# A change to a kernel

A Trainium2 kernel in raw Bass. Each change is traced through the code before it is run; then its result is given, and at the end why.

## The inputs

From the reference program:

~~~python
kernel_name = 'mk_audio_tower_d2_tok_audfeat1024_r4_02861c'
~~~

The reference program's inputs, by name, type and shape:

~~~text
x: float32 [4, 128, 750]
L0_tok_W: float32 [256, 128]
L0_tok_b: float32 [256]
L0_attn_Wq: float32 [256, 256]
L0_attn_bq: float32 [256]
L0_attn_Wk: float32 [256, 256]
L0_attn_bk: float32 [256]
L0_attn_Wv: float32 [256, 256]
L0_attn_bv: float32 [256]
L0_attn_Wo: float32 [256, 256]
L0_attn_bo: float32 [256]
L0_ffn_w_router: float32 [256, 8]
L0_ffn_fc1_w: float32 [8, 256, 512]
L0_ffn_fc2_w: float32 [8, 256, 256]
L0_ffn_gate_w: float32 [256, 512]
L0_ffn_up_w: float32 [256, 512]
L0_ffn_down_w: float32 [512, 256]
L1_attn_Wq: float32 [512, 256]
L1_attn_Wkv_down: float32 [64, 256]
L1_attn_Wk_up: float32 [512, 64]
L1_attn_Wv_up: float32 [512, 64]
L1_attn_Wo: float32 [256, 512]
L1_ffn_W_fc: float32 [1024, 256]
L1_ffn_ln_w: float32 [1024]
L1_ffn_ln_b: float32 [1024]
L1_ffn_W_proj: float32 [256, 1024]
~~~

## The kernel

This version passes the check below. Parts that the changes do not touch are left out, as marked.

~~~python
from contextlib import ExitStack
import numpy as np
import concourse.bass as bass
from concourse import mybir
F32 = mybir.dt.float32
F32R = mybir.dt.float32r
I32 = mybir.dt.int32
U32 = mybir.dt.uint32
ALU = mybir.AluOpType
ACT = mybir.ActivationFunctionType
AX = mybir.AxisListType
B, C, T, D = 4, 128, 750, 256
TT = 125
NT = T // TT
NG = B * NT
KD = D // 128
E, I, ISH = 8, 256, 512
SLOT = 128
NSLOT = (2 * B * T - E) // SLOT + E
LH, HD, LAT = 8, 64, 64
PAIRS = LH // 2
FH = 1024
FB = FH // 128
BANK = 512
HALF = T // 2
GT = 3 * TT
NGR = NG // 3
GAMMA_EPS = 1e-6
HEAD_STEPS = 2 * NT
STEPS = PAIRS * HEAD_STEPS
ALPHA = 0.1
LN_EPS = 1e-5
MASKED = -1.0e30
RSQRT_SEED = 0x5F3759DF
NEWTON = 3
LN_CHAIN = 3 + 3 * NEWTON
def build(nc, a, out, stop="F"):
    with ExitStack() as ctx:
        def sb(name, shape, dt=F32):
            return ctx.enter_context(nc.sbuf_tensor(name, shape, dt))
        def sem(name):
            return ctx.enter_context(nc.semaphore(name))
        KB = 60 * 1024
# ... lines 44 to 47 left out
        def lay(start, *tensors):
            handles = []
            for name, shape, dt in tensors:
                handles.append(nc.alloc_sbuf_tensor_at(name, [128, *shape], dt, offset=start))
                start += (4 * int(np.prod(shape)) + 31) // 32 * 32
            return handles + [start]
# ... lines 54 to 128 left out
        before = sb("before", [128, TT])
# ... lines 130 to 155 left out
        xs_dram = nc.dram_tensor("xs_dram", [NSLOT * SLOT, D], F32, kind="Internal").ap()
        ys_dram = nc.dram_tensor("ys_dram", [NSLOT * SLOT, D], F32, kind="Internal").ap()
        PS = ctx.enter_context(nc.psum_tensor("PS", [128, 8 * BANK], F32))
        def bank(i, lo=0, hi=BANK, p0=0, p1=128):
            return PS[p0:p1, i * BANK + lo:i * BANK + hi]
# ... lines 161 to 188 left out
        bias_split, bias_mm, b_out_ready, h_biased2 = sem("bias_split"), sem("bias_mm"), sem("b_out_ready"), sem("h_biased2")
        lnx_seq, fx_ready, fx_turned, x_hi_ready, x_split = (sem("lnx_seq"), sem("fx_ready"), sem("fx_turned"),
                                                             sem("x_hi_ready"), sem("x_split"))
        fc_mm, gelu_ready, lnf_seq, norm_ready = sem("fc_mm"), sem("gelu_ready"), sem("lnf_seq"), sem("norm_ready")
        n_turned, n_hi_ready, n_split, proj_mm, h_out = (sem("n_turned"), sem("n_hi_ready"), sem("n_split"),
# ... lines 194 to 201 left out
        PROJECT_AT = {HEAD_STEPS * p + i + 1: (p, i) for p in range(PAIRS) for i in range(NT)}
        QUERY_AT = {7: (1, 0), 8: (1, 1), 11: (2, 0), 12: (2, 1), 21: (3, 0), 23: (3, 1), 36: (4, 0), 43: (4, 1)}
        TURN_AT = {31: 0, 32: 2, 33: 4}
        KEYS_AT = {34: 0, 35: 1}
        VALUES_AT = 44
        STATS_AT, CHAIN_AT, NORM_AT = (10, 11, 19), range(21, 21 + LN_CHAIN // 2), (27, 28, 29)
        CUTS = ((0, HALF), (HALF, T))
        BANKS = ((0, BANK), (BANK, T))
        passed = {"dve": sem("dve_passed"), "pool": sem("pool_passed")}
        passes = {"dve": 0, "pool": 0}
        def wait_apart(eng, name, s, value, times):
            eng.wait_ge(s, value)
            eng.sem_inc(passed[name], 1)
            passes[name] += times
        def rsqrt(dve, var, y, e, t, seq, at, steps=None):
            for k in range(LN_CHAIN) if steps is None else steps:
                if k and steps is None:
                    dve.wait_ge(seq, at + k)
                if k == 0:
# ... lines 221 to 229 left out
                else:
                    op = dve.scalar_tensor_tensor(y, t, 1.5, y, ALU.subtract, ALU.mult, reverse0=True)
                op.then_inc(seq, 1)
        LN_CALL = 2 * NT + LN_CHAIN
        R_CALL = 2 * NT + 3
        LNX_CALL = 6 + LN_CHAIN
        LNF_CALL = 9 + LN_CHAIN + 1
# ... lines 237 to 250 left out
        def _(sp):
            sp.dma_start(x_in[:, :, :], a["x"].rearrange("b c t -> c b t")).then_inc(x_loaded, 16)
            sp.dma_start(w_tok[:, :], a["tok_wT"]).then_inc(wA_loaded, 16)
            sp.dma_start(b_tok[0:TT, :], a["tok_b"].partition_broadcast(TT)).then_inc(wA_loaded, 16)
            for w, n in ((wq0, "wq0"), (wk0, "wk0"), (wv0, "wv0"), (wo0, "wo0")):
                sp.dma_start(w[:, :, :], a[n]).then_inc(wA_loaded, 16)
            sp.dma_start(bq0[:, :], a["bq0"]).then_inc(wA_loaded, 16)
            sp.dma_start(bk0[:, :], a["bk0"]).then_inc(wA_loaded, 16)
            sp.dma_start(bv0[0:TT, :], a["bv0"].partition_broadcast(TT)).then_inc(wA_loaded, 16)
            sp.dma_start(bo0[0:TT, :], a["bo0"].partition_broadcast(TT)).then_inc(wA_loaded, 16)
            sp.dma_start(router[:, :, :], a["router"]).then_inc(wM_loaded, 16)
            for w, n in ((gate, "gate"), (up, "up"), (down, "down")):
                sp.dma_start(w[:, :, :], a[n]).then_inc(wM_loaded, 16)
            sp.dma_start(fc1[:, :, :, :], a["fc1"]).then_inc(wM_loaded, 16)
            sp.dma_start(fc2[:, :, :, :], a["fc2"]).then_inc(wM_loaded, 16)
            sp.dma_start(wf_raw[:, :], a["wfcT"].rearrange("p k n -> p (k n)")).then_inc(wF_loaded, 16)
            sp.dma_start(wp_raw[:, :], a["wprojT"].rearrange("p k n -> p (k n)")).then_inc(wF_loaded, 16)
            sp.dma_start(ln_w[:, :], a["ln_w"]).then_inc(wF_loaded, 16)
            sp.dma_start(ln_b[:, :], a["ln_b"]).then_inc(wF_loaded, 16)
            sp.wait_ge(consts_m, 8)
            for j in range(NSLOT):
                sp.dma_start(xs_dram[j * SLOT:(j + 1) * SLOT, :], zeros[:, :]).then_inc(zeroed, 16)
            def load(j, p):
                sp.dma_start(xg[:, p, :], xs_dram[bass.ds(j * SLOT, SLOT), :]).then_inc(xg_loaded[p], 16)
            if stop != "A":
                sp.wait_ge(scattered, 16 * 2 * NG)
                sp.wait_ge(down_mm, NG)
                if stop not in "AM":
                    for w, n in ((wq1, "wq1"), (wk_up, "wk_up"), (wo1, "wo1")):
                        sp.dma_start(w[0:HD, :, :], a[n]).then_inc(wC_loaded, 16)
                    for o in range(2):
                        sp.dma_start(wv_up[0:HD, :, o * LAT:(o + 1) * LAT], a["wv_up"]).then_inc(wC_loaded, 16)
                for j in range(2):
                    load(j, j)
                with sp.Fori(1, NSLOT // 2) as i:
                    for p in range(2):
                        sp.wait_ge(xg_turned, 2 * i + p - 1)
                        load(2 * i + p, p)
            if stop not in "AM":
                sp.wait_ge(fc2_mm, NSLOT)
                for o in range(2):
                    sp.dma_start(w_kv[:, :, o * LAT:(o + 1) * LAT], a["wkvdT"]).then_inc(wC_loaded, 16)
            if stop == "F":
                with sp.Fori(0, NGR) as g:
                    sp.wait_ge(h_out, 3 * g + 3)
                    sp.dma_start(out.rearrange("b (t p) d -> p (b t) d", p=TT)[:, bass.ds(3 * g, 3), :],
                                 h[0:TT, bass.ds(3 * g, 3), :]).then_inc(stored, 16)
                sp.wait_ge(stored, 16 * NGR)
            if stop == "C":
                sp.wait_ge(h_lat, NT * (PAIRS * B + 1))
                sp.dma_start(out.rearrange("b (t p) d -> p (b t) d", p=TT), h[0:TT, 0:NG, :]).then_inc(stored, 16)
                sp.wait_ge(stored, 16)
            if stop in "AM":
                sp.wait_ge(h_attn if stop == "A" else h_moe, NG if stop == "A" else 2 * NG)
                sp.dma_start(out.rearrange("b (t p) d -> p (b t) d", p=TT), h[0:TT, 0:NG, :]).then_inc(stored, 16)
                sp.wait_ge(stored, 16)
        WA = 10 * 16
        @block.gpsimd
        def _(pool):
# ... lines 310 to 319 left out
            pool.iota(iota_e[:, :], pattern=[[1, E]], base=0, channel_multiplier=0,
                      allow_small_or_imprecise_dtypes=True).then_inc(consts_m, 1)
            pool.iota(iota_j[:, :], pattern=[[1, NSLOT]], base=0, channel_multiplier=0,
                      allow_small_or_imprecise_dtypes=True).then_inc(consts_m, 1)
            pool.iota(iota_c[:, :], pattern=[[SLOT, NG]], base=0, channel_multiplier=0,
                      allow_small_or_imprecise_dtypes=True).then_inc(consts_m, 1)
            pool.wait_ge(consts_m, 6)
            pool.memset(restart[:, :, 0:1], 0.0).then_inc(consts_m, 1)
# ... lines 328 to 369 left out
            def pick(b, n):
                pool.wait_ge(q_mm, 2 * (PAIRS * b + n + 1))
                pool.tensor_copy(w_qp[:, :, :], w_qk[:, (n + 1) % PAIRS, :, :]).then_inc(w_picked, 1)
# ... lines 373 to 400 left out
        def _(dve):
# ... lines 402 to 419 left out
            def dve_tok(b, t, at):
                dve.wait_ge(tok_mm, NT * b + t + 1)
                dve.tensor_tensor(h[0:TT, b * NT + t, :], bank(at, 0, D, 0, TT), b_tok[0:TT, :], ALU.add)\
                    .then_inc(h_tok, 1)
# ... lines 424 to 428 left out
            with dve.Fori(0, B) as b:
# ... lines 430 to 433 left out
                def dve_scores(i):
# ... lines 435 to 439 left out
                    dve.tensor_reduce(negmax[0:TT, i % 2:i % 2 + 1], bank(s, 0, n, 0, TT), AX.X, ALU.max,
                                      negate=True).then_inc(max_ready, 1)
                def dve_pT(i):
                    dve.wait_ge(p_turned, NT * b + i + 1)
                    src = bank(4, 0, (i + 1) * 128, 0, TT).rearrange("p (k q) -> p k q", q=128)[:, :, 0:TT]
                    dve.tensor_copy(pT[0:TT, i % 2, 0:i + 1, :], src).then_inc(pT_ready, 1)
                    dve.reciprocal(rinv[0:TT, i % 4:i % 4 + 1], rowsum[0:TT, i % 2:i % 2 + 1]).then_inc(rinv_ready, 1)
                def dve_h(i):
                    dve.wait_ge(wo_mm, NT * b + i + 1)
                    dve.wait_ge(h_biased, NT * b + i + 1)
                    dve.tensor_tensor(h[0:TT, b * NT + i, :], bank(7, D, 2 * D, 0, TT), h[0:TT, b * NT + i, :],
                                      ALU.add).then_inc(h_attn, 1)
# ... lines 452 to 481 left out
            MB = ISH // 128
            def dve_act_s(c, half, m):
                dve.wait_ge(silu_s_ready, MB * c + m + 1)
                dve.tensor_tensor(act_s[:, m, half * HALF:(half + 1) * HALF], silu_s[:, m % 2, :],
                                  bank(2 * (m % 3) + 1, 0, HALF), ALU.mult).then_inc(act_s_ready, 1)
            def dve_h_shared(c, b, half):
                for t in range(3):
                    dve.wait_ge(down_mm, 3 * c + t + 1)
                    hh = h[0:TT, b * NT + half * 3 + t, :]
                    dve.tensor_tensor(hh, bank(6 + t % 2, 0, D, 0, TT), hh, ALU.add).then_inc(h_shared, 1)
# ... lines 492 to 536 left out
            def step(ins):
                steps[0] += 1
                ins.then_inc(rows_step, 1)
                dve.wait_ge(rows_step, steps[0])
# ... lines 541 to 572 left out
            def dve_expert(j, p):
                dve.wait_ge(silu_ready, j + 1)
                dve.tensor_tensor(u[:, p, :], silu[:, p, :], bank(2 + p, I, 2 * I), ALU.mult).then_inc(u_ready, 1)
            def dve_uT(j, p):
                dve.wait_ge(u_turned, j + 1)
                dve.tensor_copy(uT[:, p, :, :], bank(4 + p, 0, KD * SLOT).rearrange("p (k q) -> p k q", k=KD))\
                    .then_inc(uT_ready, 1)
# ... lines 580 to 588 left out
            for c, w in enumerate((wf_raw, wp_raw)):
                dve.tensor_reduce(absum[:, c:c + 1], w[:, :], AX.X, ALU.add, apply_absolute_value=True)\
                    .then_inc(absum_ready, 1)
            dve.wait_ge(gamma_mm, 1)
# ... lines 593 to 620 left out
            def dve_k(b, c):
                lo, hi = CUTS[c]
                dve.wait_ge(kv_hi, 3 * b + c + 1)
                dve.tensor_tensor(k_lo[:, b % 2, lo:hi], bank(7, 0, hi - lo), k_hi[:, b % 2, lo:hi].bitcast(F32),
                                  ALU.subtract).then_inc(kv_ready, 1)
            def dve_v(b):
                dve.wait_ge(kv_hi, 3 * b + 3)
                dve.tensor_tensor(v_st[0:TT, :, LAT:2 * LAT],
                                  bank(7, 0, NT * LAT, 0, TT).rearrange("p (t l) -> p t l", l=LAT),
                                  v_st[0:TT, :, 0:LAT].bitcast(F32), ALU.subtract).then_inc(kv_ready, 1)
            def dve_q(b, p, c):
                lo, hi = CUTS[c]
                dve.wait_ge(q_hi, 4 * (PAIRS * b + p) + 2 * c + 2)
                for n in range(2):
                    own, other = ((0, 64), (64, 128))[::1 - 2 * n]
                    q = q_st[:, 2 * (p % 2) + n, lo:hi]
                    dve.tensor_tensor(q[other[0]:other[1], :], bank(7, 0, hi - lo, own[0], own[1]),
                                      q[own[0]:own[1], :].bitcast(F32), ALU.subtract).then_inc(q_ready, 1)
            def dve_max(g):
                dve.wait_ge(s1_mm, first + g + 1)
                dve.tensor_reduce(negmax[0:TT, g % 2:g % 2 + 1], bank(2 * (g % 2), 0, T, 0, TT), AX.X, ALU.max,
                                  negate=True).then_inc(max1_ready, 1)
            def dve_rinv(g):
                dve.wait_ge(probs1_ready, first + g + 1)
                dve.reciprocal(rinv1[0:TT, g % 2:g % 2 + 1], rowsum[0:TT, g % 2:g % 2 + 1]).then_inc(rinv1_ready, 1)
            def dve_lo(g):
                for c in range(2):
                    dve.wait_ge(p1_hi, 2 * (first + g) + c + 1)
                    src = bank(4 + c, 0, 3 * TT, 0, TT).rearrange("p (k q) -> p k q", q=TT)
                    dve.tensor_tensor(pT1[0:TT, g % 2, 3 * c:3 * c + 3, 1, :], src,
                                      pT1[0:TT, g % 2, 3 * c:3 * c + 3, 0, :].bitcast(F32), ALU.subtract)\
                        .then_inc(p1_ready, 1)
            def dve_o(g):
                t, n = g % NT, g // NT % 2
                dve.wait_ge(pv1_mm, first + g + 1)
                dve.tensor_reduce(o_T[:, n, t * TT:(t + 1) * TT],
                                  bank(6, 0, 2 * TT).rearrange("p (a q) -> p q a", a=2), AX.X, ALU.add)\
                    .then_inc(o_ready, 1)
            def dve_out(slot, b, i, at=7):
                dve.wait_ge(out1_mm, NT * slot + i + 1)
                hh = h[0:TT, b * NT + i, :]
                dve.tensor_tensor(hh, bank(at, 0, D, 0, TT), hh, ALU.add).then_inc(h_lat, 1)
# ... lines 663 to 687 left out
            layernorm(dve, 0, LN_CALL * (2 * B + 2), 1)
            first = 0
            for c in range(2):
                dve_k(0, c)
# ... lines 692 to 702 left out
            with dve.Fori(0, B) as b:
                first = STEPS * b
                for s in range(1, STEPS + 1):
                    dve_max(s + 3)
                    dve_rinv(s + 2)
                    dve_lo(s)
                    dve_o(s - 1)
                    if s in PROJECT_AT:
                        p, i = PROJECT_AT[s]
                        dve_out(PAIRS * b + p, b if p else (b + B - 1) % B, i)
                    dve_ln(b, s)
                    if s in QUERY_AT:
                        p, c = QUERY_AT[s]
                        dve_q(b, p, c)
                    if s in KEYS_AT:
                        dve_k(b + 1, KEYS_AT[s])
                dve_v(b + 1)
            for i in range(NT):
                dve_out(PAIRS * B, B - 1, i, (7, 6)[i % 2])
            dve.wait_ge(h_lat, NT * (PAIRS * B + 1))
            if stop == "C":
                return
            dve.wait_ge(bias_split, 1)
            dve.tensor_tensor(n_lo[:, :, 0:TT], ln_b[:, :].unsqueeze(2).to_broadcast([128, FB, TT]),
                              n_hi[:, :, 0:TT].bitcast(F32), ALU.subtract).then_inc(bias_split, 1)
            dve.wait_ge(bias_mm, 1)
            dve.tensor_copy(b_out[0:TT, :], bank(7, 0, D, 0, TT)).then_inc(b_out_ready, 1)
            def rounds(g):
                return 1 if isinstance(g, int) else NGR // 2 - 1
            def dve_x(g):
                layernorm(dve, 3 * g, LNX_CALL * g, rounds(g), 3, lnx_seq, fx_ready)
            def dve_x_stats(g, f):
                at = LNX_CALL * g
                if f == 0:
                    for t in range(3):
                        dve.bn_stats(bn6[0:TT, t, :], h[0:TT, 3 * g + t, :]).then_inc(lnx_seq, 1)
                else:
                    wait_apart(dve, "dve", lnx_seq, at + 3, rounds(g))
                    for t in range(3):
                        dve.bn_aggr(mv[0:TT, t, :], bn6[0:TT, t, :]).then_inc(lnx_seq, 1)
            def dve_x_norm(g):
                dve.wait_ge(lnx_seq, LNX_CALL * (g + 1))
                for t in range(3):
                    dve.tensor_scalar(xn[0:TT, t, :], h[0:TT, 3 * g + t, :], mv[0:TT, t, 0:1], yr[0:TT, t:t + 1],
                                      ALU.subtract, ALU.mult).then_inc(fx_ready, 1)
            def dve_x_lo(g):
                for k in range(KD):
                    dve.wait_ge(x_hi_ready, KD * g + k + 1)
                    dve.tensor_tensor(x_lo[:, k, :], bank(k, 0, GT), x_hi[:, k, :].bitcast(F32), ALU.subtract)\
                        .then_inc(x_split, 1)
            def dve_bn(g, p, t):
                wait_apart(dve, "dve", gelu_ready, 3 * g + t + 1, rounds(g))
                for c in range(2):
                    dve.bn_stats(bn_f[0:TT, t, c, :], hidden[0:TT, p, t, c * BANK:(c + 1) * BANK]).then_inc(lnf_seq, 1)
            def dve_norm(g, x_too=False):
                at, x_at = LNF_CALL * g, LNX_CALL * (g + 1) + 6
                wait_apart(dve, "dve", lnf_seq, at + 6, rounds(g))
                for t in range(3):
                    dve.bn_aggr(mv_f[0:TT, t, :], bn_f[0:TT, t, :, :].rearrange("p c s -> p (c s)")).then_inc(lnf_seq, 1)
                for k in range(LN_CHAIN):
                    dve.wait_ge(lnf_seq, at + 9 + k)
                    rsqrt(dve, mv_f[0:TT, :, 1], yr_f[0:TT, :], ve_f[0:TT, :], yt_f[0:TT, :], lnf_seq, at + 9, [k])
                    if x_too:
                        dve.wait_ge(lnx_seq, x_at + k)
                        rsqrt(dve, mv[0:TT, 0:3, 1], yr[0:TT, 0:3], ve[0:TT, 0:3], yt[0:TT, 0:3], lnx_seq, x_at, [k])
                dve.wait_ge(lnf_seq, at + 9 + LN_CHAIN)
                dve.scalar_tensor_tensor(nm_f[0:TT, :], mv_f[0:TT, :, 0], -1.0, yr_f[0:TT, :], ALU.mult, ALU.mult)\
                    .then_inc(lnf_seq, 1)
            def dve_n_lo(g, f):
                dve.wait_ge(n_hi_ready, FB * g + f + 1)
                dve.scalar_tensor_tensor(n_lo[:, f, :], bank(f % 2, 0, GT), ln_w[:, f:f + 1],
                                         n_hi[:, f, :].bitcast(F32), ALU.mult, ALU.subtract).then_inc(n_split, 1)
            def dve_out(g, t):
                dve.wait_ge(proj_mm, 3 * g + t + 1)
                dve.wait_ge(h_biased2, 3 * g + t + 1)
                hh = h[0:TT, 3 * g + t, :]
                dve.tensor_tensor(hh, bank(6 + t % 2, 0, D, 0, TT), hh, ALU.add).then_inc(h_out, 1)
            def dve_step(g, p, more=True, more2=True):
                if more:
                    dve_x_lo(g + 1)
                for f in range(FB):
                    dve_n_lo(g, f)
                    if more2 and f < 2:
                        dve_x_stats(g + 2, f)
                    if more and f in (2, 4, 6):
                        dve_bn(g + 1, 1 - p, (f - 2) // 2)
                if more:
                    dve_norm(g + 1, more2)
                if more2:
                    dve_x_norm(g + 2)
                for t in range(3):
                    dve_out(g, t)
            dve_x(0)
            dve_x_lo(0)
            dve_x(1)
            for t in range(3):
                dve_bn(0, 0, t)
            dve_norm(0)
            with dve.Fori(0, NGR // 2 - 1) as i:
                for p in range(2):
                    dve_step(2 * i + p, p)
            dve_step(NGR - 2, 0, True, False)
            dve_step(NGR - 1, 1, False, False)
            dve.wait_ge(passed["dve"], passes["dve"])
        @block.scalar
        def _(act):
            act.wait_ge(const_made, 2)
            act.wait_ge(wA_loaded, WA)
            with act.Fori(0, B) as b:
                for t in range(NT):
                    act.wait_ge(xn_turned, NT * b + t + 1)
                    act.copy(xT[:, :, t * TT:(t + 1) * TT],
                             bank(t, 0, KD * TT).rearrange("p (k q) -> p k q", k=KD)).then_inc(xT_ready, 1)
                for j in range(8):
                    m, half, isk = j // 2 % 2, j % 2, j // 4
                    dst = (kT if isk else qT)[:, m, half * 375:(half + 1) * 375]
                    act.wait_ge(qk_mm, 8 * b + j + 1)
                    act.activation(dst, bank(j, 0, 375), ACT.Identity,
                                   bias=(bk0 if isk else bq0s)[:, m:m + 1], scale=1.0 if isk else 1.0 / 16)\
                        .then_inc(qk_ready, 1)
                def act_exp(i):
                    n, s = (i + 1) * TT, i % 2
                    act.wait_ge(max_ready, NT * b + i + 1)
                    act.activation(probs[0:TT, s, 0:n], bank(2 * s, 0, n, 0, TT), ACT.Exp,
                                   bias=negmax[0:TT, s:s + 1], scale=1.0, accum_out=rowsum[0:TT, s:s + 1])\
                        .then_inc(probs_ready, 1)
                def act_ctx(i):
                    act.wait_ge(pv_mm, NT * b + i + 1)
                    act.wait_ge(rinv_ready, NT * b + i + 1)
                    act.mul(ctxt[0:TT, :], bank(6, 0, D, 0, TT), rinv[0:TT, i % 4:i % 4 + 1]).then_inc(ctx_ready, 1)
                def act_ctxT(i):
                    act.wait_ge(ctx_turned, NT * b + i + 1)
                    act.copy(ctxT[:, :, :], bank(7, 0, KD * TT).rearrange("p (k q) -> p k q", k=KD))\
                        .then_inc(ctxT_ready, 1)
                act_exp(0)
                for i in range(NT + 2):
                    if i + 1 < NT:
                        act_exp(i + 1)
                    if i >= 2:
                        act_ctxT(i - 2)
                    if 1 <= i <= NT:
                        act_ctx(i - 1)
            if stop == "A":
                return
            MB = ISH // 128
            def act_silu_s(c, m):
                act.wait_ge(gu_mm, MB * c + m + 1)
                if m >= 2:
                    act.wait_ge(act_s_ready, MB * c + m - 1)
                act.activation(silu_s[:, m % 2, :], bank(2 * (m % 3), 0, HALF), ACT.Silu).then_inc(silu_s_ready, 1)
            with act.Fori(0, B) as b:
                for t in range(NT):
                    act.wait_ge(xn_turned, NT * b + NG + t + 1)
                    act.copy(xT[:, :, t * TT:(t + 1) * TT],
                             bank(t, 0, KD * TT).rearrange("p (k q) -> p k q", k=KD)).then_inc(xT_ready, 1)
                act_silu_s(b, 0)
                act.wait_ge(xT_ready, NT * b + NG + NT)
                act.copy(xT_late[:, :, bass.ds(b * HALF, HALF)], xT[:, :, HALF:T]).then_inc(x_late, 1)
                for m in range(1, MB):
                    act_silu_s(b, m)
                act.wait_ge(x_late, b + 1)
            act.wait_ge(gap_ready, B)
            act.activation(gap[0:TT, 1, :], gap[0:TT, 0, :], ACT.Exp).then_inc(share_exp, 1)
            with act.Fori(B, 2 * B) as c:
                for m in range(MB):
                    act_silu_s(c, m)
            def act_xgT(j, p):
                act.wait_ge(xg_turned, j + 1)
                act.copy(xgT[:, p, :, :], bank(p, 0, KD * SLOT).rearrange("p (k q) -> p k q", k=KD))\
                    .then_inc(xgT_ready, 1)
            def act_silu(j, p):
                act.wait_ge(fc1_mm, j + 1)
                act.activation(silu[:, p, :], bank(2 + p, 0, I), ACT.Silu).then_inc(silu_ready, 1)
            def act_y(j, p, wait):
                act.wait_ge(fc2_mm, j + 1)
                if wait:
                    act.wait_ge(y_stored[p], 8 * (j - p))
                act.copy(y_out[:, p, :], bank(6 + p, 0, D)).then_inc(y_ready, 1)
            def store_y(j, p):
                act.wait_ge(y_ready, j + 1)
                act.dma_start(ys_dram[bass.ds(j * SLOT, SLOT), :], y_out[:, p, :]).then_inc(y_stored[p], 16)
# ... lines 884 to 887 left out
            act_xgT(2, 0)
            act_y(0, 0, False)
            act_silu(2, 0)
            store_y(0, 0)
            act_xgT(3, 1)
            act_y(1, 1, False)
            act_silu(3, 1)
            store_y(1, 1)
            with act.Fori(2, NSLOT // 2) as i:
                for p in range(2):
                    act_xgT(2 * i + p, p)
                    act_y(2 * i + p - 2, p, True)
                    act_silu(2 * i + p, p)
                    store_y(2 * i + p - 2, p)
            for p in range(2):
                act_y(NSLOT - 2 + p, p, True)
                store_y(NSLOT - 2 + p, p)
            if stop == "M":
# ... lines 906 to 913 left out
            def act_xT1(b, t):
                act.wait_ge(xn_turned, NT * b + 2 * NG + t + 2)
                act.copy(xT[:, :, t * TT:(t + 2) * TT],
                         bank(7, 0, KD * 2 * TT).rearrange("p (k q) -> p k q", k=KD)).then_inc(xT_ready, 2)
            def act_k(b, c):
                lo, hi = CUTS[c]
                act.wait_ge(kv_mm, 3 * b + c + 1)
                act.copy(k_hi[:, b % 2, lo:hi], bank(7, 0, hi - lo)).then_inc(kv_hi, 1)
            def act_v(b):
                act.wait_ge(kv_mm, 3 * b + 3)
                act.copy(v_st[0:TT, :, 0:LAT], bank(7, 0, NT * LAT, 0, TT).rearrange("p (t l) -> p t l", l=LAT))\
                    .then_inc(kv_hi, 1)
            def act_q(b, p, c):
                lo, hi = CUTS[c]
                act.wait_ge(q_mm, 2 * (PAIRS * b + p) + c + 1)
                for n, (p0, p1) in enumerate(((0, 64), (64, 128))):
                    act.copy(q_st[p0:p1, 2 * (p % 2) + n, lo:hi], bank(7, 0, hi - lo, p0, p1)).then_inc(q_hi, 1)
            def act_exp1(g):
                act.wait_ge(max1_ready, first + g + 1)
                act.activation(probs1[0:TT, g % 3, :], bank(2 * (g % 2), 0, T, 0, TT), ACT.Exp,
                               bias=negmax[0:TT, g % 2:g % 2 + 1], scale=1.0,
                               accum_out=rowsum[0:TT, g % 2:g % 2 + 1]).then_inc(probs1_ready, 1)
            def act_scale(g):
                act.wait_ge(rinv1_ready, first + g + 1)
                act.mul(probs1[0:TT, g % 3, :], probs1[0:TT, g % 3, :], rinv1[0:TT, g % 2:g % 2 + 1])\
                    .then_inc(scaled_ready, 1)
            def act_hi(g):
                for c in range(2):
                    act.wait_ge(p1_turned, 2 * (first + g) + c + 1)
                    src = bank(4 + c, 0, 3 * TT, 0, TT).rearrange("p (k q) -> p k q", q=TT)
                    act.copy(pT1[0:TT, g % 2, 3 * c:3 * c + 3, 0, :], src).then_inc(p1_hi, 1)
            for t in range(0, NT, 2):
                act_xT1(0, t)
            first = 0
            for c in range(2):
                act_k(0, c)
            for c in range(2):
                act_q(0, 0, c)
            act_v(0)
            act_exp1(0)
            act_exp1(1)
            act_scale(0)
            act_exp1(2)
            act_scale(1)
            act_hi(0)
            with act.Fori(0, B) as b:
                first = STEPS * b
                for s in range(1, STEPS + 1):
                    act_exp1(s + 2)
                    act_scale(s + 1)
                    act_hi(s)
                    if s in QUERY_AT:
                        p, c = QUERY_AT[s]
                        act_q(b, p, c)
                    if s in TURN_AT:
                        act_xT1(b + 1, TURN_AT[s])
                    if s in KEYS_AT:
                        act_k(b + 1, KEYS_AT[s])
                act.wait_ge(pv1_mm, STEPS * (b + 1))
                act_v(b + 1)
            if stop == "C":
                return
            act.wait_ge(h_lat, NT * (PAIRS * B + 1))
            act.wait_ge(w_picked, PAIRS * B + 1)
            act.copy(n_hi[:, :, 0:TT], ln_b[:, :].unsqueeze(2).to_broadcast([128, FB, TT])).then_inc(bias_split, 1)
            def act_x_hi(g):
                for k in range(KD):
                    act.wait_ge(fx_turned, KD * g + k + 1)
                    act.copy(x_hi[:, k, :], bank(k, 0, GT)).then_inc(x_hi_ready, 1)
            def act_gelu(g, p, t):
                s = 2 + 2 * ((3 * p + t) % 2)
                act.wait_ge(fc_mm, 3 * g + t + 1)
                act.activation(hidden[0:TT, p, t, :], bank(s, 0, FH, 0, TT), ACT.Gelu).then_inc(gelu_ready, 1)
            def act_norm(g, p):
                act.wait_ge(lnf_seq, LNF_CALL * (g + 1))
                for t in range(3):
                    act.activation(hidden[0:TT, p, t, :], hidden[0:TT, p, t, :], ACT.Identity,
                                   bias=nm_f[0:TT, t:t + 1], scale=yr_f[0:TT, t:t + 1]).then_inc(norm_ready, 1)
            def act_n_hi(g, f):
                act.wait_ge(n_turned, FB * g + f + 1)
                act.mul(n_hi[:, f, :], bank(f % 2, 0, GT), ln_w[:, f:f + 1]).then_inc(n_hi_ready, 1)
            def act_step(g, p, more=True):
                if more:
                    act_x_hi(g + 1)
                for f in range(FB):
                    act_n_hi(g, f)
                    if more and f in (2, 4, 6):
                        act_gelu(g + 1, 1 - p, (f - 2) // 2)
                if more:
                    act_norm(g + 1, 1 - p)
            act_x_hi(0)
            for t in range(3):
                act_gelu(0, 0, t)
            act_norm(0, 0)
            with act.Fori(0, NGR // 2 - 1) as i:
                for p in range(2):
                    act_step(2 * i + p, p)
            act_step(NGR - 2, 0)
            act_step(NGR - 1, 1, False)
        @block.tensor
        def _(pe):
            pe.wait_ge(wA_loaded, WA)
            pe.wait_ge(ident_made, 4)
            def embed(t, at):
                pe.matmul(bank(at, 0, D, 0, TT), ewma[:, t * TT:(t + 1) * TT], w_tok[:, :],
                          start=True, stop=True).then_inc(tok_mm, 1)
            pe.wait_ge(ew_step, 6)
            for t in range(NT):
                embed(t, t)
            with pe.Fori(0, B) as b:
                for t in range(NT):
                    pe.wait_ge(xn_ready, NT * b + t + 1)
                    for k in range(KD):
                        mm = pe.transpose(bank(t, k * TT, (k + 1) * TT), xn[0:TT, t, k * 128:(k + 1) * 128], ident[0:TT, 0:TT])
                    mm.then_inc(xn_turned, 1)
                pe.wait_ge(xT_ready, NT * b + NT)
                for j in range(8):
                    m, half, w = j // 2 % 2, j % 2, (wk0 if j // 4 else wq0)
                    for k in range(KD):
                        mm = pe.matmul(bank(j, 0, 375), w[:, k, m * 128:(m + 1) * 128],
                                       xT[:, k, half * 375:(half + 1) * 375], start=k == 0, stop=k == KD - 1)
                    mm.then_inc(qk_mm, 1)
                for t in range(NT):
                    pe.wait_ge(qk_ready, 8 * b + t + 1)
                    for k in range(KD):
                        mm = pe.matmul(bank(t, 0, D, 0, TT), xT[:, k, t * TT:(t + 1) * TT], wv0[:, k, :],
                                       start=k == 0, stop=k == KD - 1)
                    mm.then_inc(v_mm, 1)
                pe.wait_ge(qk_ready, 8 * b + 8)
                pe.wait_ge(v_ready, NT * b + NT)
                def scores(i):
                    n, s = (i + 1) * TT, 2 * (i % 2)
                    if i >= 2:
                        pe.wait_ge(probs_ready, NT * b + i - 1)
                    for lo in range(0, n, BANK):
                        hi = min(n, lo + BANK)
                        for k in range(KD):
                            mm = pe.matmul(bank(s, lo, hi, 0, TT), qT[:, k, i * TT:(i + 1) * TT], kT[:, k, lo:hi],
                                           start=k == 0, stop=k == KD - 1)
                    mm.then_inc(s_mm, 1)
                def turn_probs(i):
                    pe.wait_ge(probs_ready, NT * b + i + 1)
                    if i >= 1:
                        pe.wait_ge(pT_ready, NT * b + i)
                    for k in range(i + 1):
                        mm = pe.transpose(bank(4, k * 128, k * 128 + TT, 0, TT),
                                          probs[0:TT, i % 2, k * TT:(k + 1) * TT], ident[0:TT, 0:TT])
                    mm.then_inc(p_turned, 1)
                def weigh_values(i):
                    pe.wait_ge(pT_ready, NT * b + i + 1)
                    for k in range(i + 1):
                        mm = pe.matmul(bank(6, 0, D, 0, TT), pT[0:TT, i % 2, k, :], v0[0:TT, k, :],
                                       start=k == 0, stop=k == i)
                    mm.then_inc(pv_mm, 1)
                def turn_ctx(i):
                    pe.wait_ge(ctx_ready, NT * b + i + 1)
                    if i >= 1:
                        pe.wait_ge(h_attn, NT * b + i)
                    for k in range(KD):
                        mm = pe.transpose(bank(7, k * TT, (k + 1) * TT), ctxt[0:TT, k * 128:(k + 1) * 128],
                                          ident[0:TT, 0:TT])
                    mm.then_inc(ctx_turned, 1)
                def project(i):
                    pe.wait_ge(ctxT_ready, NT * b + i + 1)
                    for k in range(KD):
                        mm = pe.matmul(bank(7, D, 2 * D, 0, TT), ctxT[:, k, :], wo0[:, k, :],
                                       start=k == 0, stop=k == KD - 1)
                    mm.then_inc(wo_mm, 1)
                scores(0)
                scores(1)
                for i in range(NT + 2):
                    if i < NT:
                        turn_probs(i)
                    if i + 2 < NT:
# ... lines 1088 to 1103 left out
            MB = ISH // 128
# ... lines 1105 to 1144 left out
            flat = hots[0:TT, :, :].rearrange("p t e -> p (t e)")
            pe.matmul(bank(6, 0, NG * E, 0, TT), before[0:TT, :], flat, start=True, stop=True)
            pe.matmul(bank(7, 0, NG * E, 0, TT), ones[0:TT, 0:TT], flat, start=True, stop=True).then_inc(rank_mm, 1)
            pe.wait_ge(rows_ready, 1)
            pe.wait_ge(x_late, B)
# ... lines 1150 to 1152 left out
            def turn_x(j, p):
                pe.wait_ge(xg_loaded[p], 8 * (j - p) + 16)
                for k in range(KD):
                    mm = pe.transpose(bank(p, k * SLOT, (k + 1) * SLOT), xg[:, p, k * 128:(k + 1) * 128], ident[:, :])
                mm.then_inc(xg_turned, 1)
            def turn_u(j, p):
                pe.wait_ge(u_ready, j + 1)
                for k in range(KD):
                    mm = pe.transpose(bank(4 + p, k * SLOT, (k + 1) * SLOT), u[:, p, k * 128:(k + 1) * 128], ident[:, :])
                mm.then_inc(u_turned, 1)
            def first(j, p, e):
                pe.wait_ge(xgT_ready, j + 1)
                for k in range(KD):
                    mm = pe.matmul(bank(2 + p, 0, 2 * I), xgT[:, p, k, :], fc1[:, e, k, :],
                                   start=k == 0, stop=k == KD - 1)
                mm.then_inc(fc1_mm, 1)
            def second(j, p, e, wait=True):
                pe.wait_ge(uT_ready, j + 1)
                if wait:
# ... lines 1172 to 1176 left out
            def expert_of(j):
                return pe.value_load(slot_e[0:1, bass.ds(j, 1)], min_val=0, max_val=E - 1)
            pe.wait_ge(rows_ready, 2)
            turn_x(0, 0)
            first(0, 0, expert_of(0))
            turn_x(1, 1)
            turn_u(0, 0)
            first(1, 1, expert_of(1))
            turn_x(2, 0)
            second(0, 0, expert_of(0), False)
            turn_u(1, 1)
            first(2, 0, expert_of(2))
            turn_x(3, 1)
            second(1, 1, expert_of(1), False)
            turn_u(2, 0)
            first(3, 1, expert_of(3))
            with pe.Fori(2, NSLOT // 2) as i:
                for p in range(2):
# ... lines 1195 to 1198 left out
                    turn_u(j - 1, 1 - p)
                    first(j, p, e_first)
            second(NSLOT - 2, 0, expert_of(NSLOT - 2))
            turn_u(NSLOT - 1, 1)
            second(NSLOT - 1, 1, expert_of(NSLOT - 1))
            pe.wait_ge(absum_ready, 2)
            pe.wait_ge(y_ready, NSLOT)
            pe.matmul(bank(7, 0, 2), ones[:, :], absum[:, :], start=True, stop=True).then_inc(gamma_mm, 1)
            pe.wait_ge(tern_step, 1)
            if stop == "M":
# ... lines 1209 to 1211 left out
            for n in range(LH):
                for k in range(KD):
                    col = (n // 2 * KD + k) * 128 + n % 2 * LAT
                    pe.matmul(bank(0, col, col + LAT), wq1[0:HD, n, k * 128:(k + 1) * 128], wk_up[0:HD, n, :],
                              start=True, stop=True)
                mm = pe.matmul(bank(2 + n // 2, n % 2 * D, (n % 2 + 1) * D), wv_up[0:HD, n, :], wo1[0:HD, n, :],
                               start=True, stop=True)
            mm.then_inc(w_mm, 1)
            pe.wait_ge(w_folded, 6)
            def turn_x1(b, t):
                pe.wait_ge(xn_ready, NT * b + 2 * NG + 2 * NT + t + 2)
                for k in range(KD):
                    for i in range(2):
                        mm = pe.transpose(bank(7, (2 * k + i) * TT, (2 * k + i + 1) * TT),
                                          xn[0:TT, t + i, k * 128:(k + 1) * 128], ident[0:TT, 0:TT])
                mm.then_inc(xn_turned, 2)
            def keys(b, c):
                lo, hi = CUTS[c]
                for k in range(KD):
                    mm = pe.matmul(bank(7, 0, hi - lo), w_kv[:, k, :], xT[:, k, lo:hi], start=k == 0, stop=k == KD - 1)
                mm.then_inc(kv_mm, 1)
            def values():
                for t in range(NT):
                    for k in range(KD):
                        mm = pe.matmul(bank(7, t * LAT, (t + 1) * LAT, 0, TT), xT[:, k, t * TT:(t + 1) * TT],
                                       w_kv[:, k, 0:LAT], start=k == 0, stop=k == KD - 1)
                mm.then_inc(kv_mm, 1)
            def queries(b, p, c):
                lo, hi = CUTS[c]
                if c == 0:
                    pe.wait_ge(w_picked, PAIRS * b + p + 1)
                for k in range(KD):
                    mm = pe.matmul(bank(7, 0, hi - lo), w_qp[:, k, :], xT[:, k, lo:hi], start=k == 0, stop=k == KD - 1)
                mm.then_inc(q_mm, 1)
            def scores1(g, kv):
                p, n, t = g // HEAD_STEPS, g // NT % 2, g % NT
                q = q_st[:, 2 * (p % 2) + n, t * TT:(t + 1) * TT]
                if g >= 2:
                    pe.wait_ge(probs1_ready, first + g - 1)
                for kh in (k_hi, k_lo):
                    for lo, hi in BANKS:
# ... lines 1253 to 1255 left out
            def turn_probs1(g):
                pe.wait_ge(scaled_ready, first + g + 1)
                for c in range(2):
                    if g:
                        pe.wait_ge(p1_ready, 2 * (first + g) - 1 + c)
                    for k in range(3):
                        mm = pe.transpose(bank(4 + c, k * TT, (k + 1) * TT, 0, TT),
# ... lines 1263 to 1265 left out
            def weigh1(g):
                pe.wait_ge(p1_ready, 2 * (first + g) + 2)
                pe.wait_ge(o_ready, first + g + 1)
                for k in range(NT):
                    mm = pe.matmul(bank(6, 0, 2 * TT), v_st[0:TT, k, :],
# ... lines 1271 to 1273 left out
            def project1(p, i, at=7):
                for n in range(2):
                    mm = pe.matmul(bank(at, 0, D, 0, TT), o_T[:, n, i * TT:(i + 1) * TT],
                                   w_vo[:, 2 * p + n, :], start=n == 0, stop=n == 1)
                mm.then_inc(out1_mm, 1)
# ... lines 1279 to 1308 left out
            values()
            first = 0
            for g in range(3):
                scores1(g, 0)
            turn_probs1(0)
            scores1(3, 0)
            with pe.Fori(0, B) as b:
                first = STEPS * b
                for s in range(1, STEPS + 1):
                    if s + 3 in range(HEAD_STEPS, STEPS + 1, HEAD_STEPS):
                        pe.wait_ge(q_ready, 4 * (PAIRS * b + (s + 3) // HEAD_STEPS + 1))
                    if s + 3 == STEPS:
                        pe.wait_ge(kv_ready, 3 * (b + 1) + 2)
                    scores1(s + 3, b if s + 3 < STEPS else b + 1)
                    turn_probs1(s)
                    if s in PROJECT_AT:
                        p, i = PROJECT_AT[s]
                        bank7_free(b, s)
                        project1((p - 1) % PAIRS, i)
                    if s in QUERY_AT:
                        bank7_free(b, s)
                        queries(b, *QUERY_AT[s])
                    if s in TURN_AT:
                        bank7_free(b, s)
                        turn_x1(b + 1, TURN_AT[s])
                    if s in KEYS_AT:
                        bank7_free(b, s)
                        pe.wait_ge(xT_ready, NT * (b + 1) + 2 * NG + NT)
                        keys(b + 1, KEYS_AT[s])
                    if s == VALUES_AT:
                        bank7_free(b, s)
                        values()
                    if s == 1:
                        pe.wait_ge(kv_ready, 3 * b + 3)
                    weigh1(s - 1)
            pe.wait_ge(kv_ready, 3 * B + 3)
            pe.wait_ge(o_ready, STEPS * B + 1)
            for i in range(NT):
                if i >= 2:
                    pe.wait_ge(h_lat, NT * PAIRS * B + i - 1)
                project1(PAIRS - 1, i, (7, 6)[i % 2])
            pe.wait_ge(h_lat, NT * (PAIRS * B + 1))
            pe.wait_ge(max1_ready, STEPS * B + 4)
            pe.wait_ge(p1_ready, 2 * (STEPS * B + 1))
            pe.wait_ge(scaled_ready, STEPS * B + 2)
            pe.wait_ge(rinv1_ready, STEPS * B + 3)
            pe.wait_ge(q_ready, 4 * (PAIRS * B + 1))
            if stop == "C":
                return
            pe.wait_ge(bias_split, 2)
            for f in range(FB):
                for half, nt in enumerate((n_hi, n_lo)):
                    mm = pe.matmul(bank(7, 0, D, 0, TT), nt[:, f, 0:TT], w_p[:, f, :],
                                   start=f == 0 and half == 0, stop=f == FB - 1 and half == 1)
            mm.then_inc(bias_mm, 1)
            def turn_x3(g):
                pe.wait_ge(fx_ready, 3 * g + 3)
                for k in range(KD):
                    for t in range(3):
                        mm = pe.transpose(bank(k, t * TT, (t + 1) * TT), xn[0:TT, t, k * 128:(k + 1) * 128],
                                          ident[0:TT, 0:TT])
                    mm.then_inc(fx_turned, 1)
            def fc(g, p, t, half, wait=True):
                s = 2 + 2 * ((3 * p + t) % 2) + half
                if half == 0:
                    pe.wait_ge(x_split, KD * g + KD)
                    if wait:
                        pe.wait_ge(gelu_ready, 3 * g + t - 1)
                for k in range(KD):
                    for part, xt in enumerate((x_hi, x_lo)):
                        mm = pe.matmul(bank(s, 0, BANK, 0, TT), xt[:, k, t * TT:(t + 1) * TT],
                                       w_f[:, k, half * BANK:(half + 1) * BANK],
                                       start=k == 0 and part == 0, stop=k == KD - 1 and part == 1)
                if half:
                    mm.then_inc(fc_mm, 1)
            def turn_n(g, p, f):
                if f == 0:
                    pe.wait_ge(norm_ready, 3 * g + 3)
                if f >= 2:
                    pe.wait_ge(n_split, FB * g + f - 1)
                for t in range(3):
                    mm = pe.transpose(bank(f % 2, t * TT, (t + 1) * TT), hidden[0:TT, p, t, f * 128:(f + 1) * 128],
                                      ident[0:TT, 0:TT])
                mm.then_inc(n_turned, 1)
            def proj(g, t, first=False):
                pe.wait_ge(n_split, FB * g + FB)
                if not first or t == 2:
                    pe.wait_ge(h_out, 3 * g + t - 1)
                for f in range(FB):
                    for half, nt in enumerate((n_hi, n_lo)):
                        mm = pe.matmul(bank(6 + t % 2, 0, D, 0, TT), nt[:, f, t * TT:(t + 1) * TT], w_p[:, f, :],
                                       start=f == 0 and half == 0, stop=f == FB - 1 and half == 1)
                mm.then_inc(proj_mm, 1)
            def step3(g, p, more=True, first=False):
                if more:
                    turn_x3(g + 1)
                    pe.wait_ge(x_split, KD * g + 2 * KD)
                for f in range(FB):
                    turn_n(g, p, f)
                    if more and f in (1, 3, 5):
                        fc(g + 1, 1 - p, f // 2, 0)
                    if more and f in (2, 4, 6):
                        fc(g + 1, 1 - p, f // 2 - 1, 1)
                for t in range(3):
                    proj(g, t, first)
            turn_x3(0)
            pe.wait_ge(b_out_ready, 1)
            for t in range(3):
                for half in range(2):
                    fc(0, 0, t, half, t == 2)
            step3(0, 0, True, True)
            step3(1, 1)
            with pe.Fori(1, NGR // 2 - 1) as i:
                for p in range(2):
                    step3(2 * i + p, p)
            step3(NGR - 2, 0)
            step3(NGR - 1, 1, False)
def layout(x, L0_tok_W, L0_tok_b, L0_attn_Wq, L0_attn_bq, L0_attn_Wk, L0_attn_bk, L0_attn_Wv, L0_attn_bv, L0_attn_Wo,
           L0_attn_bo, L0_ffn_w_router, L0_ffn_fc1_w, L0_ffn_fc2_w, L0_ffn_gate_w, L0_ffn_up_w, L0_ffn_down_w,
           L1_attn_Wq, L1_attn_Wkv_down, L1_attn_Wk_up, L1_attn_Wv_up, L1_attn_Wo, L1_ffn_W_fc, L1_ffn_ln_w,
           L1_ffn_ln_b, L1_ffn_W_proj):
    kp = lambda w: np.moveaxis(np.asarray(w).reshape(*w.shape[:-2], -1, 128, w.shape[-1]), -2, 0)
    cols = lambda v: np.asarray(v).reshape(-1, 128).T
    heads = lambda w: np.asarray(w).reshape(LH, HD, -1).transpose(1, 0, 2)
    arrays = dict(
        x=x, tok_wT=np.asarray(L0_tok_W).T, tok_b=L0_tok_b, wq0=kp(L0_attn_Wq), wk0=kp(L0_attn_Wk), wv0=kp(L0_attn_Wv),
        wo0=kp(L0_attn_Wo), bq0=cols(L0_attn_bq), bk0=cols(L0_attn_bk), bv0=L0_attn_bv, bo0=L0_attn_bo,
        router=kp(L0_ffn_w_router), fc1=kp(L0_ffn_fc1_w), fc2=kp(L0_ffn_fc2_w), gate=kp(L0_ffn_gate_w), up=kp(L0_ffn_up_w),
        down=kp(L0_ffn_down_w), wq1=heads(L1_attn_Wq), wkvdT=kp(np.asarray(L1_attn_Wkv_down).T), wk_up=heads(L1_attn_Wk_up),
        wv_up=heads(L1_attn_Wv_up), wo1=heads(np.asarray(L1_attn_Wo).T), wfcT=kp(np.asarray(L1_ffn_W_fc).T),
        ln_w=cols(L1_ffn_ln_w), ln_b=cols(L1_ffn_ln_b), wprojT=kp(np.asarray(L1_ffn_W_proj).T))
    return {n: np.ascontiguousarray(v) for n, v in arrays.items()}
def kernel(**inputs):
    import concourse.bacc as bacc
    from concourse.bass_utils import run_bass_kernel_spmd
    nc = bacc.Bacc("TRN2", target_bir_lowering=False, num_devices=1)
    arrays = layout(**inputs)
    a = {n: nc.dram_tensor(f"in_{n}", v.shape, mybir.dt.from_np(v.dtype), kind="ExternalInput").ap()
         for n, v in arrays.items()}
    out = nc.dram_tensor("out", (B, T, D), F32, kind="ExternalOutput").ap()
    build(nc, a, out)
    r = run_bass_kernel_spmd(nc, [{f"in_{n}": v for n, v in arrays.items()}], core_ids=[0])
    return r.results[0]["out"]
~~~

## The check

Each version is built for the chip and then run in the instruction-level simulator with its race detector on. The run must end, and the outputs must be finite and agree with the reference within bounds. A version can fail by a data race, a semaphore race, a deadlock, NaN or inf, wrong values, a read of memory that it has not written, or a refusal by the build. The simulator fills memory that was never written with NaN and refuses most reads of bytes that still belong to an earlier tile.

## Change 1, to the kernel above

~~~diff
--- before.py
+++ after.py
@@ -778,26 +778,28 @@
                 hh = h[0:TT, 3 * g + t, :]
                 dve.tensor_tensor(hh, bank(6 + t % 2, 0, D, 0, TT), hh, ALU.add).then_inc(h_out, 1)
             def dve_step(g, p, more=True, more2=True):
-                if more:
-                    dve_x_lo(g + 1)
                 for f in range(FB):
                     dve_n_lo(g, f)
                     if more2 and f < 2:
                         dve_x_stats(g + 2, f)
-                    if more and f in (2, 4, 6):
-                        dve_bn(g + 1, 1 - p, (f - 2) // 2)
+                    if more and f in (2, 4, 7):
+                        dve_bn(g + 1, 1 - p, f // 2 - 1)
                 if more:
                     dve_norm(g + 1, more2)
                 if more2:
                     dve_x_norm(g + 2)
-                for t in range(3):
-                    dve_out(g, t)
+                dve_out(g, 0)
+                dve_out(g, 1)
+                if more2:
+                    dve_x_lo(g + 2)
+                dve_out(g, 2)
             dve_x(0)
             dve_x_lo(0)
             dve_x(1)
             for t in range(3):
                 dve_bn(0, 0, t)
             dve_norm(0)
+            dve_x_lo(1)
             with dve.Fori(0, NGR // 2 - 1) as i:
                 for p in range(2):
                     dve_step(2 * i + p, p)
@@ -992,24 +994,25 @@
             def act_n_hi(g, f):
                 act.wait_ge(n_turned, FB * g + f + 1)
                 act.mul(n_hi[:, f, :], bank(f % 2, 0, GT), ln_w[:, f:f + 1]).then_inc(n_hi_ready, 1)
-            def act_step(g, p, more=True):
-                if more:
-                    act_x_hi(g + 1)
+            def act_step(g, p, more=True, more2=True):
                 for f in range(FB):
                     act_n_hi(g, f)
-                    if more and f in (2, 4, 6):
-                        act_gelu(g + 1, 1 - p, (f - 2) // 2)
+                    if more and f in (2, 4, 7):
+                        act_gelu(g + 1, 1 - p, f // 2 - 1)
                 if more:
                     act_norm(g + 1, 1 - p)
+                if more2:
+                    act_x_hi(g + 2)
             act_x_hi(0)
             for t in range(3):
                 act_gelu(0, 0, t)
             act_norm(0, 0)
+            act_x_hi(1)
             with act.Fori(0, NGR // 2 - 1) as i:
                 for p in range(2):
                     act_step(2 * i + p, p)
-            act_step(NGR - 2, 0)
-            act_step(NGR - 1, 1, False)
+            act_step(NGR - 2, 0, True, False)
+            act_step(NGR - 1, 1, False, False)
         @block.tensor
         def _(pe):
             pe.wait_ge(wA_loaded, WA)
@@ -1384,6 +1387,7 @@
             def turn_n(g, p, f):
                 if f == 0:
                     pe.wait_ge(norm_ready, 3 * g + 3)
+                    pe.wait_ge(x_split, KD * g + 2 * KD)
                 if f >= 2:
                     pe.wait_ge(n_split, FB * g + f - 1)
                 for t in range(3):
@@ -1399,30 +1403,31 @@
                         mm = pe.matmul(bank(6 + t % 2, 0, D, 0, TT), nt[:, f, t * TT:(t + 1) * TT], w_p[:, f, :],
                                        start=f == 0 and half == 0, stop=f == FB - 1 and half == 1)
                 mm.then_inc(proj_mm, 1)
-            def step3(g, p, more=True, first=False):
-                if more:
-                    turn_x3(g + 1)
-                    pe.wait_ge(x_split, KD * g + 2 * KD)
+            def step3(g, p, more=True, more2=True, first=False):
                 for f in range(FB):
                     turn_n(g, p, f)
                     if more and f in (1, 3, 5):
                         fc(g + 1, 1 - p, f // 2, 0)
                     if more and f in (2, 4, 6):
                         fc(g + 1, 1 - p, f // 2 - 1, 1)
-                for t in range(3):
-                    proj(g, t, first)
+                proj(g, 0, first)
+                proj(g, 1, first)
+                if more2:
+                    turn_x3(g + 2)
+                proj(g, 2, first)
             turn_x3(0)
             pe.wait_ge(b_out_ready, 1)
             for t in range(3):
                 for half in range(2):
                     fc(0, 0, t, half, t == 2)
-            step3(0, 0, True, True)
+            turn_x3(1)
+            step3(0, 0, first=True)
             step3(1, 1)
             with pe.Fori(1, NGR // 2 - 1) as i:
                 for p in range(2):
                     step3(2 * i + p, p)
-            step3(NGR - 2, 0)
-            step3(NGR - 1, 1, False)
+            step3(NGR - 2, 0, True, False)
+            step3(NGR - 1, 1, False, False)
 def layout(x, L0_tok_W, L0_tok_b, L0_attn_Wq, L0_attn_bq, L0_attn_Wk, L0_attn_bk, L0_attn_Wv, L0_attn_bv, L0_attn_Wo,
            L0_attn_bo, L0_ffn_w_router, L0_ffn_fc1_w, L0_ffn_fc2_w, L0_ffn_gate_w, L0_ffn_up_w, L0_ffn_down_w,
            L1_attn_Wq, L1_attn_Wkv_down, L1_attn_Wk_up, L1_attn_Wv_up, L1_attn_Wo, L1_ffn_W_fc, L1_ffn_ln_w,
~~~

### Trace

1. The hunks, in order.
 - DVE `dve_step`: `dve_x_lo(g + 1)` leaves the head and `dve_x_lo(g + 2)` goes between `dve_out(g, 1)` and `dve_out(g, 2)`. The third `dve_bn` moves from f = 6 to f = 7. Touches banks 0/1, x_hi, x_lo, x_split.
 - DVE prologue: `dve_x_lo(1)` after `dve_norm(0)`.
 - ACT `act_step`: `act_x_hi(g + 1)` leaves the head and `act_x_hi(g + 2)` goes to the tail under `more2`; the third gelu moves to f = 7; `act_x_hi(1)` joins the prologue. Touches x_hi, x_hi_ready.
 - PE `turn_n`: new `pe.wait_ge(x_split, KD * g + 2 * KD)` at f == 0.
 - PE `step3`: the head's `turn_x3(g + 1)` and its x_split wait go; `turn_x3(g + 2)` goes between proj 1 and proj 2; `turn_x3(1)` joins the prologue; the last calls change flags.

2. Constants: NT = 6, NG = 24, NGR = 8, KD = 2, FB = 8, GT = 375. Groups are g = 0..7, two per Fori trip on DVE and ACT (i = 0, 1, 2 covers g = 0..5).

3. Moved bn and gelu. The index `f // 2 - 1` gives 0, 1, 2 for f = 2, 4, 7, the same t as before. PE signals fc_mm for t = 2 at f = 6, ahead of `turn_n(g, p, 7)`. ACT at f = 7 first does `act_n_hi(g, 7)`, then the gelu; both inputs come from PE work that needs only n_split up to FB*g + 6. No cycle there. The `wait_apart` calls in `dve_bn` keep their number, so `passes["dve"]` is unchanged.

4. Does `act_x_hi(g + 2)` overwrite x_hi while fc(g + 1) still reads it? Before it, ACT ran `act_gelu(g + 1, 1 - p, 2)`, which waits `fc_mm` ≥ 3(g + 1) + 3. That increment is on the last fc matmul of g + 1, and the Trainium skill's TensorE page says matmuls complete in program order. So all reads of x_hi and x_lo by fc(g + 1) are over. `dve_x_lo(g + 2)` waits `x_hi_ready` ≥ KD*(g + 2) + k + 1, which follows that ACT wait, so x_lo is covered by the same line.

5. Does `turn_x3(g + 2)` overwrite banks 0 or 1 while the n transposes are still being read? It follows `proj(g, 0)`, which waits `n_split` ≥ FB*g + FB. `dve_n_lo` for f = 6 and 7 waits on n_hi_ready and then itself reads the bank, so ACT and DVE reads are both done. The reads close at that wait.

6. xn: `dve_x_norm(g + 2)` writes xn after the transposes of g + 1 read it? DVE finished `dve_x_lo(g + 1)` in step g - 1 (or in the prologue for g = 0), and that depends on x_hi_ready, hence fx_turned for g + 1. Covered.

7. A cycle inside a middle step, g = 2? PE after `proj(2, 1)` waits `fx_ready` ≥ 15 for turn_x3(4). DVE emits that in `dve_x_norm(4)`, placed before `dve_out(2, 0)`. It needs `dve_norm(3)`, which needs gelu(3), whose fc matmuls were issued at f ≤ 6. ACT's `act_x_hi(4)` follows `act_norm(3)`, fed by lnf_seq from `dve_norm(3)`. DVE `dve_x_lo(4)` then gets x_hi_ready, and `dve_out(2, 2)` gets proj_mm. proj(2, 2) needs h_out ≥ 7, given by `dve_out(2, 0)`, earlier in DVE order. No cycle.

8. Bank 6 between groups: `proj(g, 0)` waits only `h_out` ≥ 3g - 1, while `dve_out(g - 1, 2)` also reads bank 6. The n_split wait in the same proj is met by `dve_n_lo(g, 7)`, which runs on DVE after `dve_out(g - 1, 2)`; ScalarE/VectorE queues are strict FIFO. The order survives the move.

9. Prologue. PE: `turn_x3(0)`, fc for t = 0..2, `turn_x3(1)`. The fc calls wait x_split ≥ 2, so `dve_x_lo(0)` has read banks 0/1 before turn_x3(1) overwrites them. fx_ready ≥ 6 comes from `dve_x(1)`, ahead of the bn calls. ACT `act_x_hi(1)` follows gelu(0), so fc(0) is finished with x_hi. `dve_x_lo(1)` then raises x_split to 4. `turn_n(0, 0, 0)` waits x_split ≥ 0 + 4: met.

10. The new wait in `turn_n` over all groups. The increments: `dve_x_lo(g)` adds KD = 2 to x_split. Calls: groups 0 and 1 in the prologue; in the Fori, more2 defaults to True, so g = 0..5 gives groups 2..7. `dve_step(NGR - 2, 0, True, False)` and `dve_step(NGR - 1, 1, False, False)` add none. The total is 8 × 2 = 16.
 - g = 0: needs 4, from group 1.
 - g = 2: needs 8, from group 3, done in step 1.
 - g = 6: needs 2·6 + 4 = 16, from group 7, done in step 5. Met.
 - g = 7: `step3(NGR - 1, 1, False, False)` calls `turn_n(7, 1, 0)`, which needs 2·7 + 4 = 18.

11. Can anything else raise x_split to 18? Before the change the same expression stood under `if more:` and so ran at most for g = 6, needing 16. The new line in `turn_n` has only `if f == 0` above it. Printed lines increment x_split only in `dve_x_lo`; `bias_split` is another semaphore. Its numbering starts at group 0, as `fc` with `KD * g + KD` shows, so extra counts from an unseen line would make those fc waits too weak. No printed line supplies the missing 2.

12. Consequence: PE stops at `turn_n(7, 1, 0)`. `n_turned` stays at 56, so ACT stops at `act_n_hi(7, 0)` and DVE at `dve_n_lo(7, 0)`. `h_out` ends at 21, and SP in its last trip waits `h_out` ≥ 3·7 + 3 = 24. Nothing can move.

13. Weighing. The moved transposes, casts and subtractions close at fc_mm, n_split, x_hi_ready and x_split. The unguarded wait for 18 on a semaphore that reaches 16 is certain on every schedule, and no race was found before it. The forecast is a hang in the last group.

Verdict before the run: it deadlocks (chance of passing: 2 in 100).

### Result

The version deadlocked.

~~~text
DeadlockException: Deadlock detected!
simulate(): machine quiescent with 56 timeline(s) still parked — deadlock:
  core 0 I-3846: parked on SemWait { wait: SyncWait { sync_type: semaphore, id: 189, ant_name: Some("n_hi_ready"), wait_mode: sem_ge_imm, wait_value: Some(57), wait_reg: None }, receive_overhead_ns: 7 }
  core 0 I-5278: parked on SemWait { wait: SyncWait { sync_type: semaphore, id: 188, ant_name: Some("n_turned"), wait_mode: sem_ge_imm, wait_value: Some(57), wait_reg: None }, receive_overhead_ns: 8 }
[cut]
~~~

## Trying a fix

Steps 10 to 12 found it: the `x_split` wait of `turn_n` lacks a `more` guard. The message's `n_turned` and `n_hi_ready` waits for 57 = 8·7 + 1 are group 7's first. The repair must restore that guard; `step3` knows `more`.

~~~diff
--- before.py
+++ after.py
@@ -1388,5 +1388,4 @@
                 if f == 0:
                     pe.wait_ge(norm_ready, 3 * g + 3)
-                    pe.wait_ge(x_split, KD * g + 2 * KD)
                 if f >= 2:
                     pe.wait_ge(n_split, FB * g + f - 1)
@@ -1405,4 +1404,6 @@
                 mm.then_inc(proj_mm, 1)
             def step3(g, p, more=True, more2=True, first=False):
+                if more:
+                    pe.wait_ge(x_split, KD * g + 2 * KD)
                 for f in range(FB):
                     turn_n(g, p, f)
~~~

The largest wait becomes 16, at g = 6, which `dve_x_lo(7)` in step 5 supplies. Group 7 needs no further wait, since no x transposes follow those of group 7. In every earlier step the wait still stands before the n transposes overwrite banks 0 and 1. The remaining risk is a race in the moved work that the hang hid, or a tie to left-out Pool lines; the printed orders look closed. Chance of passing: 91 in 100.

The patched version passed the check.

The run confirms that the hang is gone and that the moved work passes with it; the patched version was not run on a chip. The patch cures the fault and adds no order: every step with a next group still waits before its first n transpose. It gives up no part of the change but the wait's place in `turn_n`. Passing `more` into `turn_n` and guarding the wait there would also do. No run tested a single moved hunk alone.

## Why change 1 failed

The rule is that a `wait_ge` needs enough increments on every path that reaches it; it comes from the code. Before the change `if more:` in `step3` protected the last group, where no next group raises the count. A chip would hang too: the Trainium skill's page on debugging hangs lists unsatisfiable semaphore waits as a cause.

The trace in hindsight. The forecast was right, and by the real cause. Step 10 decided it by its count, and step 12 predicted the halt that the message shows. Step 11 weighed left-out lines as a possible source of increments; the deadlock settles that they do not supply the missing ones. The orders argued in steps 4 to 8 are supported by the pass of the patched version, which keeps those moves; this is simulator evidence only.

To carry over. When a wait moves out of a branch, recompute its threshold for each iteration that the branch skipped, and compare it with the increments of the semaphore that have arrived before the wait or can arrive while it is still pending.
